# A change to a kernel

A Trainium2 kernel in raw Bass. Each change is traced through the code before it is run; then its result is given, and at the end why.

## The inputs

From the reference program:

~~~python
kernel_name = 'mk_gnn_resnorm_d2_gnn_r64_6af5fe'
~~~

The reference program's inputs, by name, type and shape:

~~~text
x: float32 [512, 128]
src: int32 [16896]
dst: int32 [16896]
edge_type_3: int32 [16896]
edge_weight: float32 [16896]
L0_gnn_conv1_wih: float32 [512, 128]
L0_gnn_conv1_whh: float32 [512, 128]
L0_gnn_conv1_bih: float32 [512]
L0_gnn_conv1_bhh: float32 [512]
L0_gnn_conv1_wl: float32 [128, 128]
L0_gnn_conv1_bl: float32 [128]
L0_gnn_conv1_wr: float32 [128, 128]
L0_gnn_conv2_wih: float32 [512, 128]
L0_gnn_conv2_whh: float32 [512, 128]
L0_gnn_conv2_bih: float32 [512]
L0_gnn_conv2_bhh: float32 [512]
L0_gnn_conv2_wl: float32 [128, 128]
L0_gnn_conv2_bl: float32 [128]
L0_gnn_conv2_wr: float32 [128, 128]
L1_gnn_weight: float32 [3, 128, 128]
~~~

## The kernel

This version passes the check below. Parts that the changes do not touch are left out, as marked.

~~~python
from contextlib import ExitStack
import numpy as np
import concourse.bass as bass
from concourse import mybir
F32 = mybir.dt.float32
F16 = mybir.dt.float16
I32 = mybir.dt.int32
ACT = mybir.ActivationFunctionType
ALU = mybir.AluOpType
P = 128
# ... lines 11 to 23 stand in the diff
    NR = rgcn_w.shape[0]
# ... lines 25 to 36 stand in the diff
    NPE, NG = 4, 8
    NM = NPE + NG
    GR = NM // 2
    BLOCKS = TILES // NM
    PT = BLOCKS * NPE
    GT = BLOCKS * NG
# ... lines 43 to 49 stand in the diff
    code_table = nc.dram_tensor("code_table", (PT, P), F16, kind="Internal").ap()
    with ExitStack() as ctx:
        early, recurrent_only = ctx.enter_context(ExitStack()), ctx.enter_context(ExitStack())
        def sb_early(name, shape, dt):
            return early.enter_context(nc.sbuf_tensor(name, shape, dt))
        def sb_recurrent(name, shape, dt):
            return recurrent_only.enter_context(nc.sbuf_tensor(name, shape, dt))
        def sb(name, shape, dt):
            return ctx.enter_context(nc.sbuf_tensor(name, shape, dt))
        def sem(name):
            return ctx.enter_context(nc.semaphore(name))
        def pair(name):
            return [sem(f"{name}_{h}") for h in range(2)]
        gates = ctx.enter_context(nc.psum_tensor("gates", [P, 2, 2, 2 * HN], F32))
        work = ctx.enter_context(nc.psum_tensor("work", [P, 4, 512], F32))
        gate_bank = [gates[:, b // 2, b % 2, :] for b in range(4)]
        table_bank = [[gate_bank[2], gate_bank[3], work[:, 2, :], work[:, 3, :]],
                      [work[:, 0, :], work[:, 1, :], work[:, 3, :], gate_bank[2]]]
        sum_bank = [work[:, b, 0:HN] for b in (3, 2)]
# ... lines 69 to 83 stand in the diff
        tanh_c = sb_recurrent("tanh_c", [P, 2, HN], F32)
        prod_ig = sb_recurrent("prod_ig", [P, 2, HN], F32)
        prod_fc = sb_recurrent("prod_fc", [P, 2, HN], F32)
        cell = sb_recurrent("cell", [P, 2, HN], F32)
        recurrent_only.close()
        code_onehot.append(sb("code_onehot1", [P, NB, BATCH * P], F16))
# ... lines 90 to 95 stand in the diff
        rgcn_sb = sb("rgcn_sb", [P, NR, C], F32)
        src_steps = sb("src_steps", [P, T, K], I32)
        src_edges = sb("src_edges", [P, GT], I32)
# ... lines 99 to 106 left out
        ident = sb("ident", [P, P], F32)
# ... lines 108 to 114 left out
        block_iota = sb("block_iota", [P, NB], F32)
        xT = sb("xT", [P, N], F32)
        xT_biased = sb("xT_biased", [P, N], F32)
        rgcn_centred = sb("rgcn_centred", [P, NR * C], F32)
        wihT = [sb(f"wihT{l}", [P, G], F32) for l in range(2)]
# ... lines 120 to 128 stand in the diff
        h1T = sb("h1T", [P, N], F32)
        y = sb("y", [P, K, C], F32)
        stats = sb("stats", [P, K, 6], F32)
# ... lines 132 to 134 left out
        rstd = sb("rstd", [P, K], F32)
        x2 = sb("x2", [P, K, C], F32)
        yT = sb("yT", [P, N], F32)
        table2_sb = sb("table2_sb", [P, K, NR * C], F32)
        table2_hi = sb("table2_hi", [P, K, NR * C], F16)
        table2_lo = sb("table2_lo", [P, K, NR * C], F16)
        edge_rows = sb("edge_rows", [P, 2, NG, C], F32)
        msg_full = sb("msg_full", [P, 2, GR, C], F32)
        dst_onehot = [rows[:, s // 2, s % 2, :] for s in range(2 * NM)]
        code = sb("code", [P, PT * P], F16)
        aggT = sb("aggT", [P, N], F32)
        result = sb("result", [P, K, C], F32)
        x_loaded = sem("x_loaded")
        wih_loaded = [sem(f"wih_loaded{l}") for l in range(2)]
# ... lines 149 to 155 stand in the diff
        nodes_loaded = sem("nodes_loaded")
        edges_loaded = sem("edges_loaded")
        code_computed = sem("code_computed")
        code_stored = sem("code_stored")
        code_loaded = sem("code_loaded")
        ident_ready = sem("ident_ready")
        ident16_ready = sem("ident16_ready")
        iota_ready = sem("iota_ready")
# ... lines 164 to 174 stand in the diff
        projected = sem("projected")
        table_hi = sem("table_hi")
        table_lo = sem("table_lo")
        table_stored = sem("table_stored")
        rows_in = [sem(f"rows_in{s}") for s in range(SLOTS)]
        gates0 = pair("gates0")
        gates1 = pair("gates1")
        if_ready = pair("if_ready")
        g_ready = pair("g_ready")
        o_ready = pair("o_ready")
        ig_ready = pair("ig_ready")
        c_ready = pair("c_ready")
# ... lines 187 to 195 left out
        residual_ready = sem("residual_ready")
        mean_ready = sem("mean_ready")
        centred_ready = sem("centred_ready")
# ... lines 199 to 236 left out
        def _(sp):
            def store_chunk(l, k):
# ... lines 239 to 253 stand in the diff
            sp.dma_start(bias_in[:, 1, 1, :], bhh[1].rearrange("(a g) -> a g", a=1)).then_inc(bias_loaded[1], 16)
            sp.dma_start(bl1_col[:, :], bl[0].rearrange("(p a) -> p a", a=1)).then_inc(bl_loaded, 16)
            sp.dma_start(bl2_col[:, :], bl[1].rearrange("(p a) -> p a", a=1)).then_inc(bl_loaded, 16)
            sp.dma_start(bl2_rows[:, :], bl[1].partition_broadcast(P)).then_inc(bl_loaded, 16)
# ... lines 258 to 264 stand in the diff
                           (dst_edges, dst_cols), (norm_edges, norm_cols)):
                sp.dma_start(buf[:, :], a).then_inc(edges_loaded, 16)
            sp.wait_ge(code_computed, 1)
            sp.dma_start(code_table, code_tiles[:, :]).then_inc(code_stored, 16)
            sp.wait_ge(code_stored, 16)
# ... lines 270 to 314 left out
                        ).then_inc(edge_rows_in[c % 2][n], 16)
        @block.scalar
# ... lines 317 to 373 stand in the diff
                                   bias=bl1_col[:, :]).then_inc(h1T_ready, 1)
                if l == 0:
# ... lines 376 to 382 stand in the diff
            def norm_std(which):
                act.wait_ge(ln, which * (2 * K + 4) + 2 * K + 3)
# ... lines 385 to 416 left out
        def _(dve):
            def split_whh(l):
                dve.wait_ge(whh_loaded[l], 16)
                dve.tensor_scalar(whh_hi[l][:, :], whhT[l][:, :], W_SCALE, None,
                                  op0=ALU.mult).then_inc(whh_ready, 1)
# ... lines 422 to 432 stand in the diff
                                  ALU.add).then_inc(bias_ready, 1)
                dve.wait_ge(bias_zeroed, 1)
                dve.wait_ge(bias_ready, 3 * l + 1)
                dve.tensor_copy(bias_parts[0:1, l, :], bias_sum[:, l, :]).then_inc(bias_ready, 1)
                dve.wait_ge(bias_ready, 3 * l + 2)
                dve.tensor_tensor(bias_parts[LO:LO + 1, l, :], bias_sum[:, l, :], bias_parts[0:1, l, :],
                                  ALU.subtract).then_inc(bias_ready, 1)
            dve.memset(zeros16[:, :], 0.0).then_inc(warm_ready, 1)
            dve.memset(ones16[:, :], 1.0)
# ... lines 442 to 464 stand in the diff
                dve.scalar_tensor_tensor(code_tiles[:, :], rel_tiles[:, :], float(N), src_tiles[:, :],
                                         op0=ALU.mult, op1=ALU.add).then_inc(code_computed, 1)
                dve.tensor_copy(dst_f[:, :], dst_edges[:, :]).then_inc(edge_ready, 1)
                dve.scalar_tensor_tensor(msg_index[:, :], src_edges[:, :], float(NR), rel_edges[:, :],
                                         op0=ALU.mult, op1=ALU.add).then_inc(edge_ready, 1)
# ... lines 470 to 473 left out
            def add_bias_to_residual():
                dve.wait_ge(bl_loaded, 48)
                dve.wait_ge(x_loaded, 16)
                dve.wait_ge(nodes_loaded, 16)
                dve.tensor_scalar(xT_biased[:, :], xT[:, :], bl2_col[:, :], None, op0=ALU.add).then_inc(residual_ready, 1)
                for k in range(K):
                    dve.tensor_tensor(x_nodes[:, k, :], x_nodes[:, k, :], bl2_rows[:, :], ALU.add
                                      ).then_inc(residual_ready, 1)
            def centre_weights():
                dve.wait_ge(mean_ready, 1)
                dve.tensor_tensor(rgcn_centred[:, :], rgcn_sb[:, :, :].rearrange("p r c -> p (r c)"),
                                  work[:, 0, 0:NR * C], ALU.subtract).then_inc(centred_ready, 1)
            def new_h(h, counted):
                dve.wait_ge(tanh_ready[h], counted)
                dve.scalar_tensor_tensor(h_full[:, h, :], act_o[:, h, :], H_SCALE, tanh_c[:, h, :],
                                         op0=ALU.mult, op1=ALU.mult).then_inc(h_full_ready[h], 1)
            def low_of_h(h, counted):
                dve.wait_ge(h_hi_ready[h], counted)
                dve.tensor_tensor(h_lo[:, h, :], h_full[:, h, :], h_hi[:, h, :], ALU.subtract
                                  ).then_inc(h_lo_ready[h], 1)
            def first_cell(h):
                dve.wait_ge(g_ready[h], l * T + 1)
                dve.tensor_tensor(cell[:, h, :], act_if[:, h, 0:HN], act_g[:, h, :], ALU.mult).then_inc(c_ready[h], 1)
            def build_codes(blocks):
# ... lines 498 to 550 stand in the diff
                ins.then_inc(ln, 1)
            def statistics(which, summed, first, residual):
                for h in range(2):
                    chunks = (2 * h, 2 * h + 1)
                    dve.wait_ge(summed, first + h)
# ... lines 556 to 606 left out
        def _(pe):
# ... lines 608 to 610 left out
            def project(l, inT, k, first=False, last=False):
                return pe.matmul(table_bank[l][k], inT[:, k * P:(k + 1) * P], wihT[l][:, :], start=first, stop=last,
                                 skip_group_check=True)
            def keep_warm(bank, n):
                for _ in range(n):
# ... lines 616 to 633 stand in the diff
                project(0, xT, k, first=True)
            pe.wait_ge(bias_ready, 3)
            for k in range(K - 1):
# ... lines 637 to 647 stand in the diff
            pe.matmul(work[:, 2, :], linT[:, 1, :], xT[:, :], start=True, stop=False, skip_group_check=True)
            for l in range(2):
                hi, lo = whh_hi[l], whh_lo[l]
                def input_part(h, b):
# ... lines 652 to 659 left out
                def products(h, b, weights, state, last=False):
                    for q, gate in enumerate(BANKS[b]):
                        for w in weights:
                            mm = pe.matmul(gates[:, h, b, q * HN:(q + 1) * HN], w[:, gate * P:(gate + 1) * P],
                                           state[:, h, :], start=False, stop=last and q == 1,
                                           skip_group_check=True)
                    return mm
                def recurrent(h, split):
                    pe.wait_ge(h_hi_ready[h], split)
                    products(h, 0, (hi, lo), h_hi)
                    pe.wait_ge(h_lo_ready[h], split)
# ... lines 671 to 710 stand in the diff
                        mm = pe.matmul(sum_bank[h][:, k * P:(k + 1) * P], h_full[:, h, k * P:(k + 1) * P],
                                       linT[:, 2, :], start=False, stop=(k == 1), skip_group_check=True)
                    mm.then_inc(sage_done, 1)
                    pe.matmul(turned_bank[h], linT[:, 2, :], h_full[:, h, :], start=False, stop=True,
                              skip_group_check=True).then_inc(turned_sum_done, 1)
                def sage_turned(h):
                    pe.wait_ge(h_full_ready[h], T * (l + 1))
                    pe.matmul(work[:, 2, h * HN:(h + 1) * HN], linT[:, 0, :], h_full[:, h, :], start=False, stop=True,
                              skip_group_check=True).then_inc(sage_done, 1)
                if l == 0:
# ... lines 721 to 752 stand in the diff
                    sage_node_major(0)
                    keep_warm(gate_bank[0], 1)
                    sage_node_major(1)
                    keep_warm(gate_bank[3], 2)
            pe.wait_ge(centred_ready, 1)
# ... lines 758 to 798 left out
def lay_out(arrays):
    n, c = arrays["in_x"].shape
    laid = {"turned_x": arrays["in_x"].T}
    for l in range(2):
        for w in ("wih", "whh"):
            laid[f"turned_{w}{l}"] = arrays[f"in_L0_gnn_conv{l + 1}_{w}"].T
    laid["turned_lin"] = np.stack([arrays[f"in_L0_gnn_conv{l}_{w}"].T for l in (1, 2) for w in ("wl", "wr")], axis=1)
# ... lines 806 to 811 stand in the diff
def kernel(**inputs):
    import concourse.bacc as _bacc
    from concourse.bass_utils import run_bass_kernel_spmd as _run
    nc = _bacc.Bacc("TRN2", target_bir_lowering=False, num_devices=1)
    arrays, aps = {}, {}
# ... lines 817 to 819 left out
        aps[name] = nc.dram_tensor(f"in_{name}", a.shape, mybir.dt.from_np(a.dtype), kind="ExternalInput").ap()
    out = nc.dram_tensor("out", inputs["x"].shape, F32, kind="ExternalOutput").ap()
    laid = lay_out(arrays)
    for name, a in laid.items():
        arrays[name] = a
        aps[name] = nc.dram_tensor(name, a.shape, mybir.dt.from_np(a.dtype), kind="ExternalInput").ap()
# ... lines 826 to 831 stand in the diff
    return r.results[0]["out"]
~~~

## The check

Each version is built for the chip and then run in the instruction-level simulator with its race detector on. The run must end, and the outputs must be finite and agree with the reference within bounds. A version can fail by a data race, a semaphore race, a deadlock, NaN or inf, wrong values, a read of memory that it has not written, or a refusal by the build. The simulator fills memory that was never written with NaN and refuses most reads of bytes that still belong to an earlier tile.

## Change 1, to the kernel above

~~~diff
--- before.py
+++ after.py
@@ -11,13 +11,15 @@
 H_SCALE = 2.0 ** 8
 W_SCALE = 2.0 ** 7
 G_SCALE = H_SCALE * W_SCALE
+X_SCALE = 2.0 ** 4
+WX_SCALE = G_SCALE / X_SCALE
 EPS = 1e-5
 LO = 32
 WARM = 8
 GATE_I, GATE_F, GATE_G, GATE_O = range(4)
 BANKS = ((GATE_I, GATE_F), (GATE_G, GATE_O))
 def build_program(nc, x, src, rel, turned_x, src_by_step, step_columns, src_cols, rel_cols, dst_cols, norm_cols,
-                  turned_wih, turned_whh, turned_lin, bih, bhh, bl, rgcn_w, out):
+                  bias_columns, turned_wih, turned_whh, turned_lin, bih, bhh, bl, rgcn_w, out):
     N, C = x.shape
     E = src.shape[0]
     T = E // N
@@ -25,12 +27,10 @@
     K = N // P
     G = 4 * C
     HN = N // 2
-    UN = 4
-    IT = (T - 1) // UN
-    SPAN = (T - 1) // 2
-    DIRECT = (1, 1 + SPAN)
+    DIRECT = (1, 3, 8, 17)
+    BY_ONEHOT = (0,) + DIRECT
+    XS = len(BY_ONEHOT)
     DEEP = 5
-    RUNS = (SPAN - 1) // DEEP
     SLOTS = DEEP * K
     fetched = [(l, t) for l in range(2) for t in range(1, T) if t not in DIRECT]
     TILES = E // P
@@ -43,7 +43,7 @@
     BATCH = 2 * NPE
     AHEAD = 4
     NB = NR * K
-    assert C == P and RUNS * DEEP == SPAN - 1 and TILES == PT + GT and N == G and NM == NB and NM <= SLOTS
+    assert C == P and TILES == PT + GT and N == G and NM == NB and NM <= SLOTS
     gate_table = [nc.dram_tensor(f"gate_table{l}", (N, 2 * G), F16, kind="Internal").ap() for l in range(2)]
     msg_table = nc.dram_tensor("msg_table", (N, NR * C), F32, kind="Internal").ap()
     msg_rows = msg_table.rearrange("n (r c) -> (n r) c", c=C)
@@ -69,15 +69,20 @@
         turned_bank = [work[:, b, 0:HN] for b in (1, 0)]
         whhT = [sb_early(f"whhT{l}", [P, G], F32) for l in range(2)]
         lin_in = sb_early("lin_in", [P, 4, C], F32)
-        src0_in = sb_early("src0_in", [P, N], I32)
-        src_direct = sb_early("src_direct", [P, 2, N], I32)
-        src_direct16 = sb_early("src_direct16", [P, 2, N], F16)
+        src_direct = sb_early("src_direct", [P, XS, N], I32)
+        src_direct16 = sb_early("src_direct16", [P, XS, N], F16)
         bias_in = sb_early("bias_in", [1, 2, 2, G], F32)
         bias_sum = sb_early("bias_sum", [1, 2, G], F32)
         early.close()
         code_onehot = [sb("code_onehot0", [P, NB, BATCH * P], F16)]
         msg_hi = sb("msg_hi", [P, AHEAD, GR, C], F16)
-        src_onehot = sb_recurrent("src_onehot", [P, 3, K, N], F16)
+        src_onehot = sb_recurrent("src_onehot", [P, XS, K, N], F16)
+        x_hi = sb_recurrent("x_hi", [P, K, C], F16)
+        x_lo = sb_recurrent("x_lo", [P, K, C], F16)
+        xg_hi = sb_recurrent("xg_hi", [P, 2, N], F16)
+        xg_lo = sb_recurrent("xg_lo", [P, 2, N], F16)
+        wih_hi = [sb_recurrent(f"wih_hi{l}", [P, G], F16) for l in range(2)]
+        wih_lo = [sb_recurrent(f"wih_lo{l}", [P, G], F16) for l in range(2)]
         act_g = sb_recurrent("act_g", [P, 2, HN], F32)
         act_if = sb_recurrent("act_if", [P, 2, 2 * HN], F32)
         act_o = sb_recurrent("act_o", [P, 2, HN], F32)
@@ -90,6 +95,8 @@
         msg_lo = sb("msg_lo", [P, AHEAD, GR, C], F16)
         x_nodes = sb("x_nodes", [P, K, C], F32)
         bias_parts = sb("bias_parts", [LO + 1, 2, G], F16)
+        bias_in_cols = sb("bias_in_cols", [P, 2, 2, 4], F32)
+        bias_cols = sb("bias_cols", [P, 2, 4], F32)
         bl1_col = sb("bl1_col", [P, 1], F32)
         bl2_col = sb("bl2_col", [P, 1], F32)
         bl2_rows = sb("bl2_rows", [P, C], F32)
@@ -120,9 +127,8 @@
         whh_hi = [sb(f"whh_hi{l}", [P, G], F16) for l in range(2)]
         whh_lo = [sb(f"whh_lo{l}", [P, G], F16) for l in range(2)]
         linT = sb("linT", [P, 4, C], F32)
-        src0_row = sb("src0_row", [P, N], F16)
-        table_sb = sb("table_sb", [P, K, 2, G], F16)
         rows = sb("rows", [P, SLOTS, 2, G], F16)
+        table_sb = rows[:, 0:K, :, :]
         h_full = sb("h_full", [P, 2, HN], F32)
         h_hi = sb("h_hi", [P, 2, HN], F16)
         h_lo = sb("h_lo", [P, 2, HN], F16)
@@ -149,7 +155,8 @@
         whh_loaded = [sem(f"whh_loaded{l}") for l in range(2)]
         bias_loaded = [sem(f"bias_loaded{l}") for l in range(2)]
         src_loaded = sem("src_loaded")
-        src0_loaded = sem("src0_loaded")
+        cols_loaded = sem("cols_loaded")
+        cols_ready = sem("cols_ready")
         lin_loaded = sem("lin_loaded")
         bl_loaded = sem("bl_loaded")
         rgcn_loaded = sem("rgcn_loaded")
@@ -164,11 +171,17 @@
         edge_ready = sem("edge_ready")
         bias_zeroed = sem("bias_zeroed")
         bias_ready = sem("bias_ready")
-        src0_row_ready = sem("src0_row_ready")
-        src0_ready = sem("src0_ready")
-        src_direct_loaded = sem("src_direct_loaded")
-        src_direct_cast = sem("src_direct_cast")
-        direct_ready = [sem(f"direct_ready{e}") for e in range(2)]
+        src_loaded_by = [sem(f"src_loaded_by{e}") for e in range(XS)]
+        src_cast = [sem(f"src_cast{e}") for e in range(XS)]
+        onehot_built = [sem(f"onehot_built{e}") for e in range(XS)]
+        x_hi_ready = sem("x_hi_ready")
+        x_lo_ready = sem("x_lo_ready")
+        wih_hi_ready = sem("wih_hi_ready")
+        wih_lo_ready = sem("wih_lo_ready")
+        x_turned = sem("x_turned")
+        x_gathered = [sem(f"x_gathered_{part}") for part in ("hi", "lo")]
+        xg_hi_ready = sem("xg_hi_ready")
+        xg_lo_ready = sem("xg_lo_ready")
         whh_ready = sem("whh_ready")
         lin_ready = sem("lin_ready")
         warm_ready = sem("warm_ready")
@@ -239,15 +252,19 @@
                 sp.wait_ge(table_lo, l * K + k + 1)
                 sp.dma_start(gate_table[l][k * P:(k + 1) * P, :],
                              table_sb[:, k, :, :].rearrange("p a g -> p (a g)")).then_inc(table_stored, 16)
+            def load_src(e):
+                sp.dma_start(src_direct[:, e, :], src_by_step[BY_ONEHOT[e], :].partition_broadcast(P)
+                             ).then_inc(src_loaded_by[e], 16)
             sp.dma_start(xT[:, :], turned_x).then_inc(x_loaded, 16)
-            sp.dma_start(src0_in[:, :], src_by_step[0, :].partition_broadcast(P)).then_inc(src0_loaded, 16)
+            load_src(0)
             sp.dma_start(bias_in[:, 0, 0, :], bih[0].rearrange("(a g) -> a g", a=1)).then_inc(bias_loaded[0], 16)
+            sp.dma_start(bias_in_cols[:, :, :, :], bias_columns).then_inc(cols_loaded, 16)
             sp.dma_start(src_steps[:, :, :], step_columns).then_inc(src_loaded, 16)
+            load_src(1)
             sp.dma_start(whhT[0][:, :], turned_whh[0]).then_inc(whh_loaded[0], 16)
             sp.dma_start(lin_in[:, :, :], turned_lin).then_inc(lin_loaded, 16)
-            for e, t in enumerate(DIRECT):
-                sp.dma_start(src_direct[:, e, :], src_by_step[t, :].partition_broadcast(P)
-                             ).then_inc(src_direct_loaded, 16)
+            for e in range(2, XS):
+                load_src(e)
             sp.dma_start(wihT[1][:, :], turned_wih[1]).then_inc(wih_loaded[1], 16)
             sp.dma_start(whhT[1][:, :], turned_whh[1]).then_inc(whh_loaded[1], 16)
             sp.dma_start(bias_in[:, 1, 0, :], bih[1].rearrange("(a g) -> a g", a=1)).then_inc(bias_loaded[1], 16)
@@ -258,7 +275,6 @@
             for k in range(K):
                 store_chunk(0, k)
             sp.dma_start(rgcn_sb[:, :, :], rgcn_w.rearrange("r i o -> i r o")).then_inc(rgcn_loaded, 16)
-            sp.dma_start(x_nodes[:, :, :], x.rearrange("(k p) c -> p k c", p=P)).then_inc(nodes_loaded, 16)
             for buf, a in ((src_tiles, src), (rel_tiles, rel)):
                 sp.dma_start(buf[:, :], a[0:PT * P].rearrange("(t p) -> t p", p=P)).then_inc(edges_loaded, 16)
             for buf, a in ((src_edges, src_cols[:, PT:]), (rel_edges, rel_cols[:, PT:]),
@@ -317,57 +333,83 @@
         def _(act):
             act.dma_start(wihT[0][:, :], turned_wih[0]).then_inc(wih_loaded[0], 16)
             act.dma_start(bias_in[:, 0, 1, :], bhh[0].rearrange("(a g) -> a g", a=1)).then_inc(bias_loaded[0], 16)
+            act.dma_start(x_nodes[:, :, :], x.rearrange("(k p) c -> p k c", p=P)).then_inc(nodes_loaded, 16)
             act.preload_act_table(ACT.Sigmoid)
-            act.wait_ge(src0_loaded, 16)
-            act.activation(src0_row[:, :], src0_in[:, :], ACT.Copy).then_inc(src0_row_ready, 1)
-            def table_parts(l):
-                if l == 1:
-                    act.wait_ge(table_stored, 16 * K)
-                for k in range(K):
-                    act.wait_ge(projected, l * K + k + 1)
-                    act.activation(table_sb[:, k, 0, :], table_bank[l][k], ACT.Copy).then_inc(table_hi, 1)
-            table_parts(0)
+            def high_of_wih(l):
+                act.wait_ge(wih_loaded[l], 16)
+                act.activation(wih_hi[l][:, :], wihT[l][:, :], ACT.Copy, scale=WX_SCALE).then_inc(wih_hi_ready, 1)
+            def high_of_x(nodes):
+                act.activation(x_hi[:, :, :].rearrange("p k c -> p (k c)"), nodes, ACT.Copy, scale=X_SCALE
+                               ).then_inc(x_hi_ready, 1)
+            high_of_wih(0)
+            act.wait_ge(src_loaded_by[0], 16)
+            act.activation(src_direct16[:, 0, :], src_direct[:, 0, :], ACT.Copy).then_inc(src_cast[0], 1)
+            act.wait_ge(nodes_loaded, 16)
+            high_of_x(x_nodes[:, :, :].rearrange("p k c -> p (k c)"))
+            def table_part(l, k):
+                act.wait_ge(projected, l * K + k + 1)
+                act.activation(table_sb[:, k, 0, :], table_bank[l][k], ACT.Copy).then_inc(table_hi, 1)
+            for k in range(K):
+                table_part(0, k)
             def tanh_of_cell(h, counted):
                 act.wait_ge(c_ready[h], counted)
                 act.activation(tanh_c[:, h, :], cell[:, h, :], ACT.Tanh).then_inc(tanh_ready[h], 1)
             def high_of_h(h, counted):
                 act.wait_ge(h_full_ready[h], counted)
                 act.activation(h_hi[:, h, :], h_full[:, h, :], ACT.Copy).then_inc(h_hi_ready[h], 1)
-            def gates_i_f(h, counted, scale):
+            def gates_i_f(h, counted):
                 act.wait_ge(gates0[h], counted)
-                act.activation(act_if[:, h, :], gates[:, h, 0, :], ACT.Sigmoid, scale=scale).then_inc(if_ready[h], 1)
-            def gate_g(h, counted, scale):
+                act.activation(act_if[:, h, :], gates[:, h, 0, :], ACT.Sigmoid, scale=1 / G_SCALE).then_inc(if_ready[h], 1)
+            def biased_i_f(l, h, counted, wanted):
+                act.wait_ge(gates0[h], counted)
+                for gate in wanted:
+                    ins = act.activation(act_if[:, h, gate * HN:(gate + 1) * HN], gates[:, h, 0, gate * HN:(gate + 1) * HN],
+                                         ACT.Sigmoid, scale=1 / G_SCALE, bias=bias_cols[:, l, gate:gate + 1])
+                ins.then_inc(if_ready[h], 1)
+            def gate_g(h, counted, bias):
                 act.wait_ge(gates1[h], counted)
-                act.activation(act_g[:, h, :], gates[:, h, 1, 0:HN], ACT.Tanh, scale=scale).then_inc(g_ready[h], 1)
-            def gate_o(h, scale):
-                act.activation(act_o[:, h, :], gates[:, h, 1, HN:], ACT.Sigmoid, scale=scale).then_inc(o_ready[h], 1)
+                act.activation(act_g[:, h, :], gates[:, h, 1, 0:HN], ACT.Tanh, scale=1 / G_SCALE, bias=bias
+                               ).then_inc(g_ready[h], 1)
+            def gate_o(h, bias):
+                act.activation(act_o[:, h, :], gates[:, h, 1, HN:], ACT.Sigmoid, scale=1 / G_SCALE, bias=bias
+                               ).then_inc(o_ready[h], 1)
+            def take_x(l, e):
+                act.wait_ge(x_gathered[0], l * XS + e + 1)
+                act.activation(xg_hi[:, e % 2, :], work[:, 0, :], ACT.Copy).then_inc(xg_hi_ready, 1)
+            act.wait_ge(cols_ready, 1)
             for l in range(2):
-                gates_i_f(0, l * T + 1, 1.0)
-                gate_g(0, l * T + 1, 1.0)
-                gate_o(0, 1.0)
-                tanh_of_cell(0, l * T + 1)
-                high_of_h(0, l * T + 1)
-                if l == 0:
-                    act.wait_ge(lin_loaded, 16)
-                    for a, scale in enumerate((1 / H_SCALE, 1.0) * 2):
-                        act.activation(linT[:, a, :], lin_in[:, a, :], ACT.Copy, scale=scale).then_inc(lin_ready, 1)
-                gates_i_f(1, l * T + 1, 1.0)
-                gate_g(1, l * T + 1, 1.0)
-                gate_o(1, 1.0)
-                tanh_of_cell(1, l * T + 1)
-                with act.Fori(0, IT) as i:
-                    for j in range(UN):
-                        now = i * UN + (l * T + j + 2)
-                        high_of_h(1, i * UN + (l * T + j + 1))
-                        gates_i_f(0, now, 1 / G_SCALE)
-                        gate_g(0, now, 1 / G_SCALE)
-                        gate_o(0, 1 / G_SCALE)
-                        gates_i_f(1, now, 1 / G_SCALE)
-                        gate_g(1, now, 1 / G_SCALE)
-                        tanh_of_cell(0, now)
-                        gate_o(1, 1 / G_SCALE)
-                        high_of_h(0, now)
-                        tanh_of_cell(1, now)
+                take_x(l, 0)
+                for t in range(T):
+                    now = l * T + t + 1
+                    by_onehot = t in BY_ONEHOT
+                    bias_g, bias_o = ((bias_cols[:, l, gate:gate + 1] for gate in (GATE_G, GATE_O)) if by_onehot
+                                      else (0.0, 0.0))
+                    if t > 0:
+                        high_of_h(1, now - 1)
+                        if t + 1 in DIRECT:
+                            take_x(l, DIRECT.index(t + 1) + 1)
+                    def i_f(h):
+                        if by_onehot:
+                            biased_i_f(l, h, now, (GATE_I, GATE_F) if t > 0 else (GATE_I,))
+                        else:
+                            gates_i_f(h, now)
+                    i_f(0)
+                    gate_g(0, now, bias_g)
+                    gate_o(0, bias_o)
+                    i_f(1)
+                    gate_g(1, now, bias_g)
+                    tanh_of_cell(0, now)
+                    gate_o(1, bias_o)
+                    if t == 0:
+                        take_x(l, 1)
+                    high_of_h(0, now)
+                    tanh_of_cell(1, now)
+                    if l == 0 and t == 0:
+                        act.wait_ge(lin_loaded, 16)
+                        for a, scale in enumerate((1 / H_SCALE, 1.0) * 2):
+                            act.activation(linT[:, a, :], lin_in[:, a, :], ACT.Copy, scale=scale).then_inc(lin_ready, 1)
+                    if l == 0 and t == 12:
+                        high_of_wih(1)
                 def sage_relu(h):
                     act.wait_ge(sage_done, h + 1)
                     act.activation(h1T[:, h * HN:(h + 1) * HN], work[:, 2, h * HN:(h + 1) * HN], ACT.Relu,
@@ -376,7 +418,13 @@
                     act.wait_ge(bl_loaded, 48)
                     sage_relu(0)
                     sage_relu(1)
-                    table_parts(1)
+                    act.wait_ge(table_stored, 16 * K)
+                    table_part(1, 0)
+                    table_part(1, 1)
+                    act.wait_ge(x_turned, 2)
+                    high_of_x(gate_bank[3])
+                    table_part(1, 2)
+                    table_part(1, 3)
             act.wait_ge(turned_sum_done, 1)
             act.activation(yT[:, 0:HN], turned_bank[0], ACT.Copy).then_inc(yT_ready[0], 1)
             act.preload_act_table(ACT.Sqrt)
@@ -422,11 +470,31 @@
                 dve.wait_ge(whh_ready, 2 * l + 1)
                 dve.scalar_tensor_tensor(whh_lo[l][:, :], whhT[l][:, :], W_SCALE, whh_hi[l][:, :],
                                          op0=ALU.mult, op1=ALU.subtract).then_inc(whh_ready, 1)
-            def table_parts(l):
-                for k in range(K):
-                    dve.wait_ge(table_hi, l * K + k + 1)
-                    dve.tensor_tensor(table_sb[:, k, 1, :], table_bank[l][k], table_sb[:, k, 0, :],
-                                      ALU.subtract).then_inc(table_lo, 1)
+            def table_part(l, k):
+                dve.wait_ge(table_hi, l * K + k + 1)
+                dve.tensor_tensor(table_sb[:, k, 1, :], table_bank[l][k], table_sb[:, k, 0, :],
+                                  ALU.subtract).then_inc(table_lo, 1)
+            def low_of_wih(l):
+                dve.wait_ge(wih_hi_ready, l + 1)
+                dve.scalar_tensor_tensor(wih_lo[l][:, :], wihT[l][:, :], WX_SCALE, wih_hi[l][:, :],
+                                         op0=ALU.mult, op1=ALU.subtract).then_inc(wih_lo_ready, 1)
+            def low_of_x(l, nodes):
+                dve.wait_ge(x_hi_ready, l + 1)
+                dve.scalar_tensor_tensor(x_lo[:, :, :].rearrange("p k c -> p (k c)"), nodes, X_SCALE,
+                                         x_hi[:, :, :].rearrange("p k c -> p (k c)"),
+                                         op0=ALU.mult, op1=ALU.subtract).then_inc(x_lo_ready, 1)
+            def take_x(l, e):
+                dve.wait_ge(x_gathered[1], l * XS + e + 1)
+                dve.tensor_copy(xg_lo[:, e % 2, :], work[:, 1, :]).then_inc(xg_lo_ready, 1)
+            def cast_src(e):
+                dve.wait_ge(src_loaded_by[e], 16)
+                dve.tensor_copy(src_direct16[:, e, :], src_direct[:, e, :]).then_inc(src_cast[e], 1)
+            def build_onehot(e):
+                dve.wait_ge(src_cast[e], 1)
+                for b in range(K):
+                    ins = dve.tensor_scalar(src_onehot[:, e, b, :], src_direct16[:, e, :], block_iota[:, b:b + 1],
+                                            None, op0=ALU.is_equal)
+                ins.then_inc(onehot_built[e], 1)
             def split_bias(l):
                 dve.wait_ge(bias_loaded[l], 32)
                 dve.tensor_tensor(bias_sum[:, l, :], bias_in[:, l, 0, :], bias_in[:, l, 1, :],
@@ -442,23 +510,20 @@
             dve.memset(bias_parts[:, :, :], 0.0).then_inc(bias_zeroed, 1)
             dve.memset(mean_of_rows[:, :], 1.0 / P)
             split_bias(0)
+            dve.wait_ge(cols_loaded, 16)
+            dve.tensor_tensor(bias_cols[:, :, :], bias_in_cols[:, :, 0, :], bias_in_cols[:, :, 1, :], ALU.add
+                              ).then_inc(cols_ready, 1)
             dve.wait_ge(iota_ready, 3)
-            dve.wait_ge(src0_row_ready, 1)
-            for b in range(K):
-                dve.tensor_scalar(src_onehot[:, 0, b, :], src0_row[:, :], block_iota[:, b:b + 1], None,
-                                  op0=ALU.is_equal).then_inc(src0_ready, 1)
-            table_parts(0)
+            build_onehot(0)
+            low_of_x(0, x_nodes[:, :, :].rearrange("p k c -> p (k c)"))
+            for k in range(K):
+                table_part(0, k)
+            low_of_wih(0)
+            take_x(0, 0)
+            cast_src(1)
+            build_onehot(1)
             dve.wait_ge(ident_ready, 2)
             dve.tensor_scalar(ident_scaled[:, :], ident[:, :], G_SCALE, None, op0=ALU.mult).then_inc(ident16_ready, 1)
-            def direct_onehot(e):
-                for b in range(K):
-                    ins = dve.tensor_scalar(src_onehot[:, 1 + e, b, :], src_direct16[:, e, :], block_iota[:, b:b + 1],
-                                            G_SCALE, op0=ALU.is_equal, op1=ALU.mult)
-                ins.then_inc(direct_ready[e], 1)
-            dve.wait_ge(src_direct_loaded, 32)
-            dve.tensor_copy(src_direct16[:, :, :], src_direct[:, :, :]).then_inc(src_direct_cast, 1)
-            dve.wait_ge(src_direct_cast, 1)
-            direct_onehot(0)
             def prepare_edges():
                 dve.tensor_copy(node_iota[:, :], node_iota_i[:, :])
                 dve.wait_ge(edges_loaded, 96)
@@ -498,53 +563,71 @@
                 if l == 1:
                     for b in blocks:
                         build_code(0, b)
+            def products(h, now):
+                dve.wait_ge(if_ready[h], now)
+                dve.tensor_tensor(prod_fc[:, h, :], act_if[:, h, HN:], cell[:, h, :], ALU.mult)
+                dve.wait_ge(g_ready[h], now)
+                dve.tensor_tensor(prod_ig[:, h, :], act_if[:, h, 0:HN], act_g[:, h, :], ALU.mult
+                                  ).then_inc(ig_ready[h], 1)
+            def new_cell(h, step):
+                dve.wait_ge(ig_ready[h], step)
+                dve.tensor_tensor(cell[:, h, :], prod_ig[:, h, :], prod_fc[:, h, :], ALU.add
+                                  ).then_inc(c_ready[h], 1)
+            def before_steps(l):
+                if l == 1:
+                    table_part(1, 0)
+                    table_part(1, 1)
+                    low_of_x(1, gate_bank[3])
+                    table_part(1, 2)
+                    table_part(1, 3)
+                    take_x(1, 0)
+                    dve.wait_ge(code_loaded, 16 * BLOCKS)
+            def meanwhile(t):
+                if t == 0:
+                    split_whh(0)
+                elif t in DIRECT[:-1]:
+                    e = DIRECT.index(t) + 2
+                    cast_src(e)
+                    build_onehot(e)
+                elif t == 4:
+                    split_bias(1)
+                elif t == 5:
+                    prepare_edges()
+                elif t == 9:
+                    split_whh(1)
+                elif t == 12:
+                    low_of_wih(1)
+                elif t == 14:
+                    add_bias_to_residual()
+                elif t == 22:
+                    centre_weights()
             for l in range(2):
-                if l == 1:
-                    dve.wait_ge(code_loaded, 16 * BLOCKS)
+                before_steps(l)
                 build_codes(range(0, 6))
                 first_cell(0)
-                build_codes(range(6, 8))
+                first_cell(1)
                 new_h(0, l * T + 1)
+                take_x(l, 1)
                 if l == 0:
-                    split_whh(0)
-                    split_bias(1)
+                    meanwhile(0)
                 low_of_h(0, l * T + 1)
-                build_codes(range(8, NB))
-                first_cell(1)
                 new_h(1, l * T + 1)
-                if l == 0:
-                    add_bias_to_residual()
-                if l == 0:
-                    split_whh(1)
-                    prepare_edges()
-                    direct_onehot(1)
-                def products(h):
-                    dve.wait_ge(if_ready[h], now)
-                    dve.tensor_tensor(prod_fc[:, h, :], act_if[:, h, HN:], cell[:, h, :], ALU.mult)
-                    dve.wait_ge(g_ready[h], now)
-                    dve.tensor_tensor(prod_ig[:, h, :], act_if[:, h, 0:HN], act_g[:, h, :], ALU.mult
-                                      ).then_inc(ig_ready[h], 1)
-                def new_cell(h):
-                    dve.wait_ge(ig_ready[h], step)
-                    dve.tensor_tensor(cell[:, h, :], prod_ig[:, h, :], prod_fc[:, h, :], ALU.add
-                                      ).then_inc(c_ready[h], 1)
-                for first, end in ((0, IT // 2), (IT // 2, IT)):
-                    if l == 0 and first > 0:
-                        centre_weights()
-                    with dve.Fori(first, end) as i:
-                        for j in range(UN):
-                            now = i * UN + (l * T + j + 2)
-                            step = i * UN + (l * (T - 1) + j + 1)
-                            low_of_h(1, step)
-                            products(0)
-                            new_cell(0)
-                            products(1)
-                            new_h(0, now)
-                            new_cell(1)
-                            low_of_h(0, now)
-                            new_h(1, now)
-                if l == 0:
-                    table_parts(1)
+                for t in range(1, T):
+                    now, step = l * T + t + 1, l * (T - 1) + t
+                    low_of_h(1, step)
+                    if t + 1 in DIRECT:
+                        take_x(l, DIRECT.index(t + 1) + 1)
+                    products(0, now)
+                    new_cell(0, step)
+                    products(1, now)
+                    new_h(0, now)
+                    new_cell(1, step)
+                    low_of_h(0, now)
+                    new_h(1, now)
+                    if l == 0:
+                        meanwhile(t)
+                    elif t in DIRECT:
+                        build_codes(range(*((6, 8), (8, 10), (10, 12), (12, 12))[DIRECT.index(t)]))
             steps = [0]
             def link(ins):
                 steps[0] += 1
@@ -616,18 +699,29 @@
                     pe.matmul(bank, zeros16[:, 0:P], zeros16[:, :], start=True, stop=True)
             pe.wait_ge(warm_ready, 1)
             keep_warm(work[:, 0, :], WARM)
-            def step0_gates(l, h, blocks):
-                for k in blocks:
-                    for b in range(2):
-                        for q, gate in enumerate(BANKS[b]):
-                            for part in range(2):
-                                mm = pe.matmul(gates[:, h, b, q * HN:(q + 1) * HN],
-                                               table_sb[:, k, part, gate * P:(gate + 1) * P],
-                                               src_onehot[:, 0, k, h * HN:(h + 1) * HN],
-                                               start=(k == 0 and q == 0 and part == 0),
-                                               stop=(k == K - 1 and q == 1 and part == 1), skip_group_check=True)
-                        if k == K - 1:
-                            mm.then_inc((gates0, gates1)[b][h], 1)
+            def gather_x(l, e):
+                pe.wait_ge(onehot_built[e], 1)
+                for part, x_part in enumerate((x_hi, x_lo)):
+                    pe.wait_ge((x_hi_ready, x_lo_ready)[part], l + 1)
+                    for k in range(K):
+                        mm = pe.matmul(work[:, part, :], x_part[:, k, :], src_onehot[:, e, k, :], start=(k == 0),
+                                       stop=(k == K - 1), skip_group_check=True)
+                    mm.then_inc(x_gathered[part], 1)
+            def gathered_part(l, e, h, b, last=False):
+                for q, gate in enumerate(BANKS[b]):
+                    for n, (w, x_part) in enumerate(((wih_hi, xg_hi), (wih_lo, xg_hi), (wih_hi, xg_lo))):
+                        mm = pe.matmul(gates[:, h, b, q * HN:(q + 1) * HN], w[l][:, gate * P:(gate + 1) * P],
+                                       x_part[:, e % 2, h * HN:(h + 1) * HN], start=(q == 0 and n == 0),
+                                       stop=(last and q == 1 and n == 2), skip_group_check=True)
+                return mm
+            def gathered_taken(l, e):
+                pe.wait_ge(xg_hi_ready, l * XS + e + 1)
+                pe.wait_ge(xg_lo_ready, l * XS + e + 1)
+            def first_gates(l):
+                gathered_taken(l, 0)
+                for h in range(2):
+                    gathered_part(l, 0, h, 0, True).then_inc(gates0[h], 1)
+                    gathered_part(l, 0, h, 1, True).then_inc(gates1[h], 1)
             pe.wait_ge(x_loaded, 16)
             pe.wait_ge(wih_loaded[0], 16)
             for k in range(K - 1):
@@ -637,11 +731,13 @@
                 add_bias(0, k, last=True).then_inc(projected, 1)
             project(0, xT, K - 1, first=True)
             add_bias(0, K - 1, last=True).then_inc(projected, 1)
-            pe.wait_ge(src0_ready, K)
-            for k in range(K):
-                pe.wait_ge(table_lo, k + 1)
-                step0_gates(0, 0, (k,))
-            step0_gates(0, 1, range(K))
+            gather_x(0, 0)
+            pe.wait_ge(wih_hi_ready, 1)
+            pe.wait_ge(table_lo, K)
+            keep_warm(work[:, 2, :], 4)
+            pe.wait_ge(wih_lo_ready, 1)
+            first_gates(0)
+            gather_x(0, 1)
             pe.wait_ge(ident16_ready, 1)
             pe.wait_ge(whh_ready, 2)
             pe.wait_ge(lin_ready, 4)
@@ -671,40 +767,42 @@
                     products(h, 0, (hi,), h_lo, True).then_inc(gates0[h], 1)
                     products(h, 1, (hi, lo), h_hi)
                     products(h, 1, (hi,), h_lo, True).then_inc(gates1[h], 1)
-                def direct_part(e, h, b):
-                    for k in range(K):
-                        for q, gate in enumerate(BANKS[b]):
-                            for part in range(2):
-                                pe.matmul(gates[:, h, b, q * HN:(q + 1) * HN],
-                                          table_sb[:, k, part, gate * P:(gate + 1) * P],
-                                          src_onehot[:, 1 + e, k, h * HN:(h + 1) * HN],
-                                          start=(k == 0 and q == 0 and part == 0), stop=False, skip_group_check=True)
-                for e, t in enumerate(DIRECT):
-                    if l == 0 and e == 1:
+                for t in range(1, T):
+                    before = l * T + t
+                    if t in DIRECT:
+                        e = DIRECT.index(t) + 1
+                        gathered_taken(l, e)
+                        for h in range(2):
+                            pe.wait_ge(if_ready[h], before)
+                            gathered_part(l, e, h, 0)
+                            pe.wait_ge(o_ready[h], before)
+                            gathered_part(l, e, h, 1)
+                    else:
+                        turn = fetched.index((l, t))
+                        j = turn % DEEP
+                        for h in range(2):
+                            for k in (2 * h, 2 * h + 1):
+                                pe.wait_ge(rows_in[j * K + k], 16 * (turn // DEEP + 1))
+                            pe.wait_ge(if_ready[h], before)
+                            input_part(h, 0)
+                            pe.wait_ge(o_ready[h], before)
+                            input_part(h, 1)
+                    if t + 1 in DIRECT:
+                        gather_x(l, DIRECT.index(t + 1) + 1)
+                    if l == 0 and t == 20:
                         pe.wait_ge(rgcn_loaded, 16)
                         pe.matmul(work[:, 0, 0:NR * C], mean_of_rows[:, :],
                                   rgcn_sb[:, :, :].rearrange("p r c -> p (r c)"), start=True, stop=True
                                   ).then_inc(mean_ready, 1)
-                    pe.wait_ge(direct_ready[e], 1)
-                    for h in range(2):
-                        pe.wait_ge(if_ready[h], l * T + t)
-                        direct_part(e, h, 0)
-                        pe.wait_ge(o_ready[h], l * T + t)
-                        direct_part(e, h, 1)
+                    if l == 1 and t == 20:
+                        pe.wait_ge(residual_ready, 1)
+                        for h in range(2):
+                            pe.matmul(turned_bank[h], linT[:, 3, :], h1T[:, h * HN:(h + 1) * HN], start=True, stop=False,
+                                      skip_group_check=True)
+                            pe.matmul(turned_bank[h], ident[:, :], xT_biased[:, h * HN:(h + 1) * HN], start=False,
+                                      stop=False, skip_group_check=True)
                     for h in range(2):
                         recurrent(h, l * (T - h) + t)
-                    with pe.Fori(0, RUNS) as i:
-                        for j in range(DEEP):
-                            before = i * DEEP + (l * T + t + j + 1)
-                            for h in range(2):
-                                for k in (2 * h, 2 * h + 1):
-                                    pe.wait_ge(rows_in[j * K + k], i * 16 + 16 * ((2 * l + e) * RUNS + 1))
-                                pe.wait_ge(if_ready[h], before)
-                                input_part(h, 0)
-                                pe.wait_ge(o_ready[h], before)
-                                input_part(h, 1)
-                            for h in range(2):
-                                recurrent(h, i * DEEP + (l * (T - h) + t + j + 1))
                 def sage_node_major(h):
                     pe.wait_ge(h_full_ready[h], T * (l + 1))
                     for k in range(2):
@@ -721,32 +819,36 @@
                     pe.wait_ge(whh_ready, 4)
                     pe.wait_ge(bias_ready, 6)
                     pe.wait_ge(wih_loaded[1], 16)
+                    pe.wait_ge(centred_ready, 1)
                     keep_warm(work[:, 0, :], 3)
                     for k in range(K - 1):
                         add_bias(1, k, first=True)
                     sage_turned(0)
                     pe.wait_ge(o_ready[1], T)
                     add_bias(1, K - 1, first=True)
+                    def turn_x(h):
+                        for k in (2 * h, 2 * h + 1):
+                            mm = pe.transpose(gate_bank[3][:, k * P:(k + 1) * P], h1T[:, k * P:(k + 1) * P], ident[:, :])
+                        mm.then_inc(x_turned, 1)
                     pe.wait_ge(h1T_ready, 1)
+                    turn_x(0)
                     project(1, h1T, 0, last=True).then_inc(projected, 1)
                     sage_turned(1)
                     project(1, h1T, 1, last=True).then_inc(projected, 1)
                     pe.wait_ge(h1T_ready, 2)
+                    turn_x(1)
                     project(1, h1T, 2, last=True).then_inc(projected, 1)
                     project(1, h1T, 3, last=True).then_inc(projected, 1)
-                    for k in range(K):
-                        pe.wait_ge(table_lo, K + k + 1)
-                        step0_gates(1, 0, (k,))
-                    step0_gates(1, 1, range(K))
+                    pe.wait_ge(table_lo, K + 2)
+                    gather_x(1, 0)
+                    pe.wait_ge(table_lo, K + 3)
                     for k in range(K):
                         pe.matmul(sum_bank[k // 2][:, k % 2 * P:(k % 2 + 1) * P], h1T[:, k * P:(k + 1) * P], linT[:, 3, :],
                                   start=(k % 2 == 0), stop=False, skip_group_check=True)
-                    pe.wait_ge(residual_ready, 1)
-                    for h in range(2):
-                        pe.matmul(turned_bank[h], linT[:, 3, :], h1T[:, h * HN:(h + 1) * HN], start=True, stop=False,
-                                  skip_group_check=True)
-                        pe.matmul(turned_bank[h], ident[:, :], xT_biased[:, h * HN:(h + 1) * HN], start=False, stop=False,
-                                  skip_group_check=True)
+                    pe.wait_ge(table_lo, K + 4)
+                    pe.wait_ge(wih_lo_ready, 2)
+                    first_gates(1)
+                    gather_x(1, 1)
                 else:
                     pe.wait_ge(o_ready[0], T * (l + 1))
                     keep_warm(gate_bank[0], WARM - 3)
@@ -806,6 +908,8 @@
     steps = arrays["in_src"].reshape(n, -1)
     laid["src_by_step"] = steps.T
     laid["step_columns"] = steps.reshape(n // P, P, -1).transpose(1, 2, 0)
+    biases = [[arrays[f"in_L0_gnn_conv{l}_{w}"].reshape(4, P) for w in ("bih", "bhh")] for l in (1, 2)]
+    laid["bias_columns"] = np.array(biases).transpose(3, 0, 1, 2)
     for name, a in (("src", "src"), ("rel", "edge_type_3"), ("dst", "dst"), ("norm", "edge_weight")):
         laid[f"{name}_cols"] = arrays[f"in_{a}"].reshape(-1, P).T
     return {name: np.ascontiguousarray(a) for name, a in laid.items()}
@@ -826,6 +930,7 @@
     both = {w: [aps[f"L0_gnn_conv{l}_{w}"] for l in (1, 2)] for w in ("bih", "bhh", "bl")}
     build_program(nc, aps["x"], aps["src"], aps["edge_type_3"], aps["turned_x"], aps["src_by_step"],
                   aps["step_columns"], aps["src_cols"], aps["rel_cols"], aps["dst_cols"], aps["norm_cols"],
+                  aps["bias_columns"],
                   [aps["turned_wih0"], aps["turned_wih1"]], [aps["turned_whh0"], aps["turned_whh1"]],
                   aps["turned_lin"], both["bih"], both["bhh"], both["bl"], aps["L1_gnn_weight"], out)
     r = _run(nc, [arrays], core_ids=[0])
~~~

### Trace

1. Hunks in order.
 - Constants: X_SCALE, WX_SCALE, new argument bias_columns; DIRECT=(1,3,8,17), XS=5.
 - Early SBUF: src0_in dropped, src_direct and src_direct16 grow from 2 to 5 steps.
 - Recurrent SBUF: src_onehot grows from 3 to 5; x_hi, x_lo, xg_hi, xg_lo, wih_hi, wih_lo added.
 - Persistent SBUF: bias_in_cols and bias_cols added after bias_parts; src0_row dropped; table_sb becomes `rows[:, 0:K, :, :]`.
 - Semaphores: per-step load, cast and one-hot, plus x and wih splits and gathers.
 - SP: load_src(e); x_nodes load moves to the ACT queue.
 - ACT: loop unrolled, bias operands, take_x into xg_hi.
 - DVE: loop unrolled, take_x into xg_lo, meanwhile(t) spreads side work.
 - PE: gather_x into work banks 0 and 1, gathered_part into gates, turn_x into gate_bank[3], mean and turned_bank matmuls move to t == 20.
 - Host: bias_columns laid out and passed.

2. Shapes. `N == G` with `G = 4 * C`, C = 128, gives N = 512, K = 4, HN = 256. `NB == NM` = 12 gives NR = 3. The old assertion on RUNS, with IT covering T-1 in fours, fits T = 33: T-1 = 32, SPAN = 16, RUNS = 3, TILES = 132 = 11*12. BLOCKS = 11, PT = 44, GT = 88.

3. Early region. `early.close()` releases it, and code_onehot0 (12*1024*2 = 24576 bytes) and msg_hi (4*6*128*2 = 6144) take its place: 30720 bytes. Old early total: whhT 4096, lin_in 2048, src0_in 2048, src_direct 4096, src_direct16 2048, bias_in 8192, bias_sum 4096 = 26624. That fitted under 30720. New total: 4096 + 2048 + 10240 + 5120 + 8192 + 4096 = 33792, which is 3072 over. Which tensor sticks out? bias_sum lies at 29696 to 33792, so its bytes from 30720 are also the first bytes of src_onehot, the next allocation.

4. Does that overlap matter? bias_sum lives on partition 0. bias_sum[:, 1, :] is at 31744 to 33792, which is src_onehot[0, 0, 1..2, :]. `split_bias(1)` runs at `t == 4`, after build_onehot(0), and `gather_x(1, 0)` reads src_onehot[:, 0] again for layer 1 with no rebuild. Partition 0 of blocks 1 and 2 then holds fp32 bias bits read as fp16. This is a real fault, met in layer 1.

5. Recurrent region, offsets from its start. Old: src_onehot 12288, act_g 2048, act_if 4096, act_o 2048, tanh_c, prod_ig, prod_fc, cell at 2048 each = 28672. After `recurrent_only.close()` come code_onehot1 (24576) and msg_lo (6144) = 30720, so the old region was covered by the two late buffers. New: src_onehot 20480; x_hi, x_lo to 22528; xg_hi, xg_lo to 26624; four wih halves to 30720; act_g to 32768; act_if to 36864; act_o to 38912; tanh_c to 40960; prod_ig to 43008; prod_fc to 45056; cell to 47104. That is 16384 bytes past the cover.

6. What is allocated over those 16384 bytes? In order after msg_lo: x_nodes (4*128*4 = 2048) at 30720, on act_g exactly; bias_parts (2048) at 32768, on act_if[:, 0, :]; bias_in_cols (64) and bias_cols (32) from 34816, on act_if[:, 1, :]; bl1_col, bl2_col, bl2_rows (512) next, also in act_if[:, 1, :]; rgcn_sb (1536) from about 35.4 KB into act_o; src_steps (33*4*4 = 528) in act_o. Small padding does not change these facts. Lines 99 to 106 are left out, so later tensors cannot be placed exactly. Could the contexts not return space? The closes in the middle of the list serve only to return it, and the old sizes fit just under their cover both times.

7. Are these lifetimes disjoint, as with code_onehot1? The first trip, t = 0, h = 1: `biased_i_f` writes act_if[:, 1, 0:256], bytes 34816 to 35840. SP issues `sp.dma_start(bl2_rows[:, :], ...).then_inc(bl_loaded, 16)` into the same bytes. Does ACT wait for it? Its wait `act.wait_ge(bl_loaded, 48)` stands after the T loop of layer 0; before t = 0 ACT waits on wih, src, nodes, projected, cols_ready, x_gathered and gates. SP issues store_chunk after the bl loads, but issue is not completion: the Trainium skill's DMA page says that completion is not FIFO per issuing engine. So nothing orders the DMA write with the ACT write.

8. The same for others. `sp.dma_start(rgcn_sb...)` against `gate_o` writing act_o: rgcn_loaded is awaited only by PE at t == 20 in the printed lines. At t = 4, DVE's split_bias(1) writes bias_parts[0:1, 1, :], which is act_if[:, 0, 256:512]; ACT's i_f at t = 5 waits gates0[0], which hangs on h_hi and h_lo issued before meanwhile(4), so those two writes are unordered. At t = 14, add_bias_to_residual writes x_nodes over act_g while ACT's gate_g for t = 15 is free to run.

9. Values would suffer too: bias_cols is overwritten by the sigmoid output of t = 0, h = 1, before `gate_g(1, now, bias_g)` reads it, and src_steps is overwritten by act_o. The gather code is in omitted lines, so its consequence is not followed.

10. Remaining places. rows slots 0 to 3 double as table_sb; layer 0's `store_chunk` reads them, and the wait before the first indirect fetch into rows is in omitted lines; ACT's `act.wait_ge(table_stored, 16 * K)` guards layer 1's rewriting. gather_x(0, 1) overwriting work banks 0 and 1 follows gathered_taken(0, 0), which waits xg_hi_ready and xg_lo_ready; this closes. For xg slot reuse, within a layer xg[e % 2] is rewritten two gathers later; at e = 2 the gather matmul follows first_gates in the in-order PE stream, and x_gathered carries that completion. PE's is_equal one-hots are 0 or 1, so fp16 is exact. Operand types for ACT bias [P, 1] fp32 are legal.

11. Semaphore counts: gates0[h] rises once per step, T per layer; ig_ready counts T-1 per layer and `step = l * (T - 1) + t` agrees. x_gathered[part] reaches l*5 + e + 1. No cycle appears in t = 0: first_gates needs xg, wih_hi, wih_lo and table_lo, gather_x(0, 1) follows it, and take_x(1) follows the gates of t = 0.

12. Weighing. The growth of the recurrent buffers past the code_onehot1 + msg_lo cover makes live tensors share bytes with the cell's working buffers. The earliest sign is an unordered pair, bl and rgcn DMA writes against ACT writes of act_if and act_o at t = 0, present on every schedule. Corrupted values follow later. The forecast is a data race; wrong values or a bad gather index come second.

Verdict before the run: it fails with a data race (chance of passing: 5 in 100).

### Result

The version failed with a data race.

~~~text
RaceCondition: Single-core race (core 0)
WRITE(src_onehot) without proper synchronization with prior op READ(bias_sum) which is DVE instruction #7, but this WRITE is only synchronized with DVE instructions through #6.
Prior Instruction I-2861 : DVE TensorTensor wait:S[bias_ready]>=2 out=[dt.float16@bias_parts_set+32768:[[1024, 1], [1, 512]]] in=[dt.float32@bias_sum_set:[[1024, 1], [1, 512]], dt.float16@bias_parts_set:[[1024, 1], [1, 512]]] op=AluOpType.subtract  update:S[bias_ready]++1
Current Instruction I-2866 : DVE TensorScalarPtr wait:S[src_cast0]>=1 out=[dt.float16@src_onehot_set:[[10240, 128], [1, 512]]] in=[dt.float16@src_direct16_set:[[2560, 128], [1, 512]], dt.float32@block_iota_set:[[12, 128], [1, 1]]] op0=AluOpType.is_equal reverse0=False op1=AluOpType.bypass reverse1=False apply_transpose=False is_tensor_scalar_addr=False is_scalar_tensor_tensor=False is_tensor_tensor_scan=False negate_second_output=False 
~~~

## Trying a fix

Step 3 found the reported overlap: bias_sum, read by split_bias(0), reaches 3072 bytes into src_onehot, which build_onehot(0) writes on DVE without a wait on that read. Steps 5 to 9 found the same slip 16384 bytes long behind msg_lo. Both regions need covers written only after their users.

~~~diff
--- before.py
+++ after.py
@@ -77,4 +77,5 @@
         code_onehot = [sb("code_onehot0", [P, NB, BATCH * P], F16)]
         msg_hi = sb("msg_hi", [P, AHEAD, GR, C], F16)
+        table2_hi = sb("table2_hi", [P, K, NR * C], F16)
         src_onehot = sb_recurrent("src_onehot", [P, XS, K, N], F16)
         x_hi = sb_recurrent("x_hi", [P, K, C], F16)
@@ -94,4 +95,7 @@
         code_onehot.append(sb("code_onehot1", [P, NB, BATCH * P], F16))
         msg_lo = sb("msg_lo", [P, AHEAD, GR, C], F16)
+        edge_rows = sb("edge_rows", [P, 2, NG, C], F32)
+        msg_full = sb("msg_full", [P, 2, GR, C], F32)
+        result = sb("result", [P, K, C], F32)
         x_nodes = sb("x_nodes", [P, K, C], F32)
         bias_parts = sb("bias_parts", [LO + 1, 2, G], F16)
@@ -143,12 +147,8 @@
         yT = sb("yT", [P, N], F32)
         table2_sb = sb("table2_sb", [P, K, NR * C], F32)
-        table2_hi = sb("table2_hi", [P, K, NR * C], F16)
         table2_lo = sb("table2_lo", [P, K, NR * C], F16)
-        edge_rows = sb("edge_rows", [P, 2, NG, C], F32)
-        msg_full = sb("msg_full", [P, 2, GR, C], F32)
         dst_onehot = [rows[:, s // 2, s % 2, :] for s in range(2 * NM)]
         code = sb("code", [P, PT * P], F16)
         aggT = sb("aggT", [P, N], F32)
-        result = sb("result", [P, K, C], F32)
         x_loaded = sem("x_loaded")
         wih_loaded = [sem(f"wih_loaded{l}") for l in range(2)]
~~~

table2_hi adds 3072 bytes, so the early cover is 33792, the new early total. edge_rows, msg_full and result add 8192, 6144 and 2048, so the later cover is 47104, the recurrent total. Buffers only move, so the space total stays. Their uses stand in left-out lines; their names place them after both layers, likely ordered through the final sums. A second race or a wrong value hidden by the first remains possible, but the printed waits close. Chance of passing: 80 in 100.

The patched version passed the check.

By the byte sums, each group now ends where its cover ends, and the run met no race or wrong value; it was not run on a chip. The patch cures the fault: it moves buffers under exact covers, adds no order and gives up no part of the change. That `table2_hi`, `edge_rows`, `msg_full` and `result` are first used late was a guess at left-out lines from their names. Neither cover was tested alone, so neither is proven by itself.

## Why change 1 failed

The rule that decides the case comes from the message: on DVE, program order alone does not count as synchronization between a compute instruction's read and a later one's write of the same bytes. Before the change `bias_sum` ended at 26624, under the cover of 30720, so no later tensor of the recurrent group shared its bytes.

On a chip the overlap does harm by the code: `split_bias(1)` at t == 4 overwrites partition 0 of blocks 1 and 2, which `gather_x(1, 0)` reads unrebuilt (not run).

The trace in hindsight. Step 3 found the reported overlap, and its byte sums hold. Step 12 rests its forecast on the recurrent buffers instead.

Step 4 describes the harm in layer 1 rightly but misses an earlier meeting: the last 1024 bytes of `bias_sum[:, 0, :]` lie in block 0, so `build_onehot(0)` already races in setup with the read in `split_bias(0)`. Step 12 is false in "The earliest sign is an unordered pair, bl and rgcn DMA writes against ACT writes": the reported pair is on DVE, before step 0.

Step 10 slips in "PE's is_equal one-hots": `build_onehot` runs on DVE, and PE only reads them.

The second fault, the overrun of steps 5 to 8, was never shown by a message of its own. The patched version lacks it, because the cover behind `msg_lo` now equals the recurrent group.

To carry over. When buffers grow in a group whose space is released to later allocations, recompute each tensor's byte range against the new owners. For every shared range, find the wait or explicit drain between the last old access and the first new write, on the same engine too.
